# A change to a kernel

A Trainium2 kernel in raw Bass. Each change is traced through the code before it is run; then its result is given, and at the end why.

## The inputs

From the reference program:

~~~python
kernel_name = 'mk_conv_seq_d2_conv_nchw384_r2_936206'
~~~

The reference program's inputs, by name, type and shape:

~~~text
x: float32 [32, 192, 32, 32]
L0_conv_qkv_w: float32 [192, 576]
L0_conv_qkv_b: float32 [576]
L0_conv_proj_w: float32 [192, 192]
L0_conv_proj_b: float32 [192]
L0_conv_rel_bias: float32 [225, 12]
L0_conv_norm1_g: float32 [192]
L0_conv_norm1_b: float32 [192]
L0_conv_norm2_g: float32 [192]
L0_conv_norm2_b: float32 [192]
L0_conv_fc1_w: float32 [192, 768]
L0_conv_fc1_b: float32 [768]
L0_conv_fc2_w: float32 [768, 192]
L0_conv_fc2_b: float32 [192]
L1_conv_gamma1: float32 [192]
L1_conv_beta1: float32 [192]
L1_conv_w_qkv: float32 [192, 576]
L1_conv_b_qkv: float32 [576]
L1_conv_w_proj: float32 [192, 192]
L1_conv_b_proj: float32 [192]
L1_conv_gamma2: float32 [192]
L1_conv_beta2: float32 [192]
L1_conv_w_fc1: float32 [192, 768]
L1_conv_b_fc1: float32 [768]
L1_conv_w_fc2: float32 [768, 192]
L1_conv_b_fc2: float32 [192]
~~~

## The kernel

This version passes the check below. Parts that the changes do not touch are left out, as marked.

~~~python
from contextlib import ExitStack
import concourse.bass as bass
from concourse import mybir
F32 = mybir.dt.float32
F16 = mybir.dt.float16
BF16 = mybir.dt.bfloat16
ALU = mybir.AluOpType
ACT = mybir.ActivationFunctionType
AX = mybir.AxisListType
IMAGES, C, SIDE = 32, 192, 32
HEADS, HD = 12, 16
PAIRS = HEADS // 2
WS, SHIFT = 8, 4
WIN = WS * WS
TOK = 2 * WIN
TILES = SIDE * SIDE // TOK
LAYERS = 2
STEPS = LAYERS * TILES
GROUP = 4
PHASES = STEPS // GROUP
HID = 4 * C
HC = HID // 128
CB = 64
WSCALE = 64.0
UNSCALE = 1.0 / WSCALE
QSCALE = HD ** -0.5
VW = HD + 1
CREDIT = 4
FIRST, LAST = 4, 4 + STEPS
EPS = 1e-5
KINDS = 4
REGIONS = 4
def visit(n):
    layer, group = ((1, 1), (0, 1), (1, 0), (0, 0))[n // GROUP % PHASES]
    return layer, group * GROUP + n % GROUP
def visit_in_layer(n):
    layer, _ = visit(n)
    return (n + (0 if layer else GROUP)) // (2 * GROUP) * GROUP + n % GROUP
def mlp_phase(s):
    return (s - FIRST) // GROUP - 1, (s - FIRST) % GROUP
def window_pieces(t):
    i, jp = t // 2, t % 2
    rows = [(0, WS, WS * i + SHIFT)] if i < 3 else [(0, SHIFT, SIDE - SHIFT), (SHIFT, SHIFT, 0)]
    cols = [(0, 2, 0, WS, SHIFT)] if jp == 0 else [
        (0, 1, 0, WS, 2 * WS + SHIFT), (1, 1, 0, SHIFT, SIDE - SHIFT), (1, 1, SHIFT, SHIFT, 0)]
    return [(w0, nw, r0, nr, c0, nc, row, col) for r0, nr, row in rows for w0, nw, c0, nc, col in cols]
def box_pairs(t, tile_view, image_view):
    tv = tile_view.rearrange("p k (w r c) -> p k w r c", w=2, r=WS)
    iv = image_view.rearrange("p k (r c) -> p k r c", r=SIDE)
    out = []
    for w0, nw, r0, nr, c0, nc, row, col in window_pieces(t):
        if nw == 2:
            for k in range(2):
                out.append((tv[:, k, :, r0:r0 + nr, :],
                            iv[:, k, row:row + nr, col:col + 2 * WS].rearrange("p r (w c) -> p w r c", w=2)))
        else:
            out.append((tv[:, :, w0, r0:r0 + nr, c0:c0 + nc], iv[:, :, row:row + nr, col:col + nc]))
    return out
def swin_program(nc, x, layers, rel_bias, ident_in, q_mask_in, k_mask_in, out):
    H2 = C // 2
    with ExitStack() as ctx:
        def sb(name, shape, dt):
            return ctx.enter_context(nc.sbuf_tensor(name, shape, dt))
        def sem(name):
            return ctx.enter_context(nc.semaphore(name))
        banks = [ctx.enter_context(nc.psum_tensor(f"bank{i}", [128, 512], F32)) for i in range(4)]
        ps_s = ctx.enter_context(nc.psum_tensor("ps_s", [128, 2, 512], F32))
        ps_t = ctx.enter_context(nc.psum_tensor("ps_t", [128, 2, 512], F32))
        ps_tr, ps_o, ps_qk, ps_v = banks
        ps_tr16 = ps_tr[:, :].bitcast(F16)
        ps_o16 = ps_o[:, :].bitcast(F16)
        ps_t16 = [ps_t[:, i, :].bitcast(F16) for i in range(2)]
        ident = sb("ident", [128, 128], F32)
        ident16 = sb("ident16", [128, 128], F16)
        pair_ident = sb("pair_ident", [128, 128], F16)
        neg_ident = sb("neg_ident", [128, 128], BF16)
        bias_ones = sb("bias_ones", [128, TOK], F16)
        q_mask = sb("q_mask", [128, REGIONS], F32)
        k_mask = sb("k_mask", [128, KINDS + 1, REGIONS], F32)
        rel = sb("rel", [128, WIN, HEADS], F32)
        rel_t = sb("rel_t", [128, 2, PAIRS, WIN], F32)
        bias_tab = sb("bias_tab", [128, 2, PAIRS, WIN], F16)
        stage = sb("stage", [128, 2, 2, HID], F32)
        scaled = sb("scaled", [128, 2, HID], F32)
        cols = sb("cols", [128, LAYERS, 4, 2], F32)
        vcol = sb("vcol", [128, 2], F32)
        row = sb("row", [1, 5 * C], F32)
        rowsum = sb("rowsum", [1, 2 * C], F32)
        w_qkv = [sb(f"w_qkv{l}", [128, 4, 3 * C], F16) for l in range(LAYERS)]
        w_proj = [sb(f"w_proj{l}", [128, 4, C], F16) for l in range(LAYERS)]
        w_fc1 = [sb(f"w_fc1{l}", [128, 4, HID], F16) for l in range(LAYERS)]
        w_fc2 = [sb(f"w_fc2{l}", [128, 2, HC, C], F16) for l in range(LAYERS)]
        row16 = sb("row16", [1, 2 * C], F16)
        b_out = [sb(f"b_out{l}", [128, 2, C], F16) for l in range(LAYERS)]
        b_fc1 = [sb(f"b_fc1{l}", [128, HC], F32) for l in range(LAYERS)]
        x_img = sb("x_img", [H2, 2, SIDE * SIDE], F32)
        x_win = sb("x_win", [H2, 2, SIDE * SIDE], F32)
        y_img = sb("y_img", [H2, 2, SIDE * SIDE], F32)
        x_new = sb("x_new", [128, GROUP, C], F32)
        x_mid = sb("x_mid", [128, GROUP, C], F32)
        x_tok = sb("x_tok", [128, TILES, C], F32)
        bn6 = sb("bn6", [128, 2, 2, 6], F32)
        mv = sb("mv", [128, 2, 2, 2], F32)
        nmean = sb("nmean", [128, 2, 2], F32)
        vare = sb("vare", [128, 2, 2], F32)
        rstd = sb("rstd", [128, 2, 2], F32)
        half = sb("half", [128, 1], F32)
        spare = sb("spare", [1, 1], F32)
        xn = sb("xn", [128, 2, 2, C], F32)
        xs = sb("xs", [128, 2, 2, 2, C], F16)
        xt = sb("xt", [128, 2, 4, TOK], F16)
        ht = sb("ht", [128, 2, 3, GROUP * TOK], F16)
        qk = sb("qk", [128, 2, 2 * HEADS, 4, HD], F16)
        qt = sb("qt", [128, 2, PAIRS, TOK], F16)
        kt = sb("kt", [128, 2, PAIRS, TOK], F16)
        v_blk = sb("v_blk", [128, 2, 2, PAIRS, 2, 2, VW], F16)
        smax = sb("smax", [128, 2, 2, PAIRS], BF16)
        p_tok = sb("p_tok", [128, 2, PAIRS, 2, WIN], F32)
        pt = sb("pt", [128, 2, 2, PAIRS, TOK], F16)
        o_raw = sb("o_raw", [128, 2, HEADS, VW], F32)
        o_inv = sb("o_inv", [128, 2, HEADS], F32)
        o_tok = sb("o_tok", [128, 2, C], F32)
        os = sb("os", [128, 2, 2, C], F16)
        ot = sb("ot", [128, 2, 3, TOK], F16)
        hid = sb("hid", [128, 2, GROUP * TOK], F32)
        hid16 = sb("hid16", [128, 2, HC, GROUP * TOK], F16)
        const_in = [sem(f"const_in{i}") for i in range(3)]
        norm_in = [sem(f"norm_in{l}") for l in range(LAYERS)]
        w_in = [sem(f"w_in{j}") for j in range(4 * LAYERS)]
        folded = sem("folded")
        made = sem("made")
        dve_chain = sem("dve_chain")
        tables = sem("tables")
        pool_chain = sem("pool_chain")
        COUNT = {name: STEPS for name in (
            "bn1a bn1b bn1 ln1b ln1 hi1 lo1 tr1 xt_done qk_mm v_mm mask_set qk_hi qk_lo v_hi v_lo tqk q_evac "
            "k_evac s_mm max_done shift exp_done tp p_hi p_lo pv o_evac inv_done o_norm o_hi o_lo to ot_done "
            "pr resid1 bn2a bn2b bn2 ln2b ln2 hi2 lo2 tr2 ht_done fc2 resid2").split()}
        AHEAD = dict.fromkeys(COUNT, GROUP)
        COUNT |= {name: PHASES * HC for name in ("fc1", "gelu", "h_hi", "h_lo")}
        AHEAD |= {name: HC for name in ("fc1", "gelu", "h_hi", "h_lo")}
        COUNT |= {name: TILES for name in ("xtr", "x_in", "otr", "y_ready")}
        AHEAD |= {name: 0 for name in ("xtr", "x_in", "otr", "y_ready")}
        COUNT["exp_loaded"], AHEAD["exp_loaded"] = PHASES, 1
        S = {name: sem(name) for name in COUNT}
        x_loaded = sem("x_loaded")
        x_ordered = sem("x_ordered")
        y_stored = sem("y_stored")
        def when(eng, it, name, n):
            eng.wait_ge(S[name], it * COUNT[name] + (n + 1 + AHEAD[name] + CREDIT))
        def stream(n, which):
            layer, t = visit(n)
            return x_tok[:, t, :] if layer else (x_new, x_mid)[which][:, t % GROUP, :]
        def run(eng, slot):
            for s in range(-2 * GROUP, FIRST):
                slot(0, s, lambda n: n >= -GROUP)
            with eng.Fori(0, IMAGES) as it:
                for s in range(FIRST, LAST):
                    slot(it, s, lambda n: True)
            for s in range(LAST, STEPS + GROUP + 8):
                slot(IMAGES - 1, s, lambda n: n < STEPS + GROUP)
        def v_places(n, par, w, part):
            src = ps_v[w * WIN:(w + 1) * WIN, 0:C].rearrange("p (g a d) -> p g a d", a=2, d=HD)[:, :, par]
            return src, v_blk[par * 64:par * 64 + 64, n % 2, part, :, par, w, 0:HD]
        block = ctx.enter_context(nc.Block())
        A, B = slice(CB, C), slice(0, CB)
        @block.sync
        def _(sp):
            sp.sem_inc(y_stored, 16)
            span = 2 * WS - 1
            def twice(v, a, n):
                return bass.AP(tensor=v.tensor, offset=v.offset + a, ap=[[0, 2], [n, CB], [1, n]])
            def column(v, a):
                return v[a:a + 128].rearrange("(c a) -> c a", a=1)
            for l, L in enumerate(layers):
                for i, name in enumerate(("g1", "b1", "g2", "b2")):
                    sp.dma_start(cols[:, l, i, 0:1], column(L[name], CB)).then_inc(norm_in[l], 16)
                    sp.dma_start(cols[:, l, i, 1:2], twice(L[name], 0, 1)).then_inc(norm_in[l], 16)
                for k, (name, n) in enumerate((("wqkv", 3 * C), ("wproj", C), ("wfc1", HID), ("wfc2", 0))):
                    j = 4 * l + k
                    if j >= 2:
                        sp.wait_ge(made, j)
                    if n:
                        sp.dma_start(stage[:, j % 2, 0, 0:n], L[name][A, :]).then_inc(w_in[j], 16)
                        sp.dma_start(stage[:, j % 2, 1, 0:n], twice(L[name], 0, n)).then_inc(w_in[j], 16)
                    else:
                        sp.dma_start(stage[:, j % 2].rearrange("p a n -> p (a n)")[:, 0:HC * C]
                                     .rearrange("p (m c) -> p m c", m=HC),
                                     L[name].rearrange("(m p) c -> p m c", p=128)).then_inc(w_in[j], 16)
                    if k == 0:
                        for i, (bias, m) in enumerate((("bqkv", 3 * C), ("bproj", C), ("bfc2", C))):
                            o = (0, 3 * C, 4 * C)[i]
                            sp.dma_start(row[:, o:o + m], L[bias].rearrange("(a c) -> a c", a=1)).then_inc(w_in[j], 16)
                        sp.dma_start(vcol[:, 0:1], column(L["bqkv"], 2 * C + CB)).then_inc(w_in[j], 16)
                        sp.dma_start(vcol[:, 1:2], twice(L["bqkv"], 2 * C, 1)).then_inc(w_in[j], 16)
                    if k == 2:
                        sp.dma_start(b_fc1[l][:, :], L["bfc1"].rearrange("(m p) -> p m", p=128),
                                     allow_slow_non_contiguous=True).then_inc(w_in[j], 16)
                    if j == 0:
                        sp.dma_start(ident[:, :], ident_in).then_inc(const_in[0], 16)
                        sp.dma_start(x_img[:, :, :], x[0].rearrange("(k p) h w -> p k (h w)", k=2)).then_inc(x_loaded, 16)
                    if j == 1:
                        for w in range(2):
                            for qr in range(WS):
                                src = bass.AP(tensor=rel_bias.tensor, offset=rel_bias.offset + qr * span * HEADS,
                                              ap=[[HEADS, WS], [span * HEADS, WS], [1, WS * HEADS]])
                                p0 = w * WIN + qr * WS
                                sp.dma_start(rel[p0:p0 + WS, :, :].rearrange("p (a b) h -> p a (b h)", a=WS), src)\
                                    .then_inc(const_in[2], 16)
                        sp.dma_start(q_mask[:, :], q_mask_in).then_inc(const_in[1], 16)
                        sp.dma_start(k_mask[:, :, :], k_mask_in).then_inc(const_in[1], 16)
            def next_image(it):
                sp.wait_ge(x_ordered, 2 * it + 2)
                following = (it + 1) % IMAGES
                sp.dma_start(x_img[:, :, :], x[following if isinstance(it, int) else sp.snap(following)]
                             .rearrange("(k p) h w -> p k (h w)", k=2)).then_inc(x_loaded, 16)
            def store(image):
                sp.dma_start(out[image].rearrange("(k p) h w -> p k (h w)", k=2), y_img[:, :, :])\
                    .then_inc(y_stored, 16)
            next_image(0)
            with sp.Fori(1, IMAGES) as it:
                next_image(it)
                when(sp, it, "y_ready", GROUP - 1)
                store(sp.snap(it - 1))
            when(sp, IMAGES - 1, "y_ready", TILES + GROUP - 1)
            store(IMAGES - 1)
            sp.wait_ge(y_stored, 16 * (IMAGES + 1))
            sp.wait_ge(x_loaded, 16 * (IMAGES + 1))
        W_DMAS = [7, 2, 3, 1]
        @block.tensor
        def _(pe):
            mm = nc.tensor.matmul
            for name in ("tr1", "qk_mm", "v_mm", "tqk", "s_mm", "shift", "tp", "pv", "to", "pr", "tr2", "fc1", "fc2",
                         "xtr", "otr"):
                pe.sem_inc(S[name], CREDIT)
            for l in range(LAYERS):
                sA1, sB1 = cols[:, l, 1, 0:1], cols[0:CB, l, 1, 1:2]
                sA2, sB2 = cols[:, l, 3, 0:1], cols[0:CB, l, 3, 1:2]
                pe.wait_ge(norm_in[l], 16 * 8)
                pe.wait_ge(w_in[4 * l], 16 * W_DMAS[0])
                pe.wait_ge(made, 1 + 4 * l)
                mm(ps_qk[0:1, 0:2 * C], sA1, stage[:, 0, 0, 0:2 * C], start=True, stop=False)
                mm(ps_qk[0:1, 0:2 * C], sB1, stage[0:CB, 0, 1, 0:2 * C], start=False, stop=True)
                for j, cs in enumerate((slice(2 * C + CB, 3 * C), slice(2 * C, 2 * C + CB))):
                    m = cs.stop - cs.start
                    mm(ps_v[0:m, j:j + 1], stage[:, 0, 0, cs], sA1, start=True, stop=False)
                    last = mm(ps_v[0:m, j:j + 1], stage[0:CB, 0, 1, cs], sB1, start=False, stop=True)
                last.then_inc(folded, 1)
                pe.wait_ge(w_in[4 * l + 1], 16 * W_DMAS[1])
                pe.wait_ge(made, 2 + 4 * l)
                mm(ps_o[0:1, 0:C], vcol[:, 0:1], stage[:, 1, 0, 0:C], start=True, stop=False)
                mm(ps_o[0:1, 0:C], vcol[0:CB, 1:2], stage[0:CB, 1, 1, 0:C], start=False, stop=True).then_inc(folded, 1)
                pe.wait_ge(w_in[4 * l + 2], 16 * W_DMAS[2])
                for m in range(HC):
                    cs = slice(m * 128, (m + 1) * 128)
                    mm(ps_s[:, 0, m:m + 1], stage[:, 0, 0, cs], sA2, start=True, stop=False)
                    last = mm(ps_s[:, 0, m:m + 1], stage[0:CB, 0, 1, cs], sB2, start=False, stop=True)
                last.then_inc(folded, 1)
            pe.wait_ge(made, 1 + 4 * LAYERS)
            pe.wait_ge(tables, 1)
            def slot(it, s, live):
                def ge(name, n):
                    when(pe, it, name, n)
                def take_tr(reader, n):
                    ge(*tr_reader)
                    tr_reader[:] = [reader, n]
                def contract(dst, w, lhs_tile, n0, n1, last_block=1, bias=None):
                    if bias is not None:
                        mm(dst, bias_ones[:, :], bias, start=True, stop=False)
                    for i, (blk, part) in enumerate(((0, 0), (2, 0), (0, 1), (1, 2), (last_block, 3))):
                        last = mm(dst, lhs_tile(blk), w[:, part, n0:n1], start=(i == 0 and bias is None), stop=(i == 4))
                    return last
                def transpose3(dst16, src):
                    nc.tensor.transpose(dst16[:, 0:TOK], src[:, 0, A], ident16[:, :])
                    for part in range(2):
                        nc.tensor.transpose(dst16[part * CB:(part + 1) * CB, TOK:2 * TOK], src[:, part, B], ident16[:, :])
                    return nc.tensor.transpose(dst16[:, 2 * TOK:3 * TOK], src[:, 1, A], ident16[:, :])
                def x_transpose(n):
                    layer, t = visit(n)
                    take_tr("x_in", visit_in_layer(n))
                    if t % GROUP == 0:
                        pe.wait_ge(x_ordered, 2 * (it + (n + GROUP) // STEPS) + t // GROUP + 1)
                    for k in range(2):
                        last = nc.tensor.transpose(ps_tr[:, k * H2:(k + 1) * H2], x_win[:, k, t * TOK:(t + 1) * TOK],
                                                   ident[0:H2, 0:H2])
                    last.then_inc(S["xtr"], 1)
                def norm1_transpose(n):
                    take_tr("xt_done", n)
                    if s == FIRST:
                        ge("y_ready", -1)
                    ge("lo1", n)
                    transpose3(ps_tr16, xs[:, 0, n % 2]).then_inc(S["tr1"], 1)
                def qk_product(n):
                    layer, t = visit(n)
                    ge("resid1", n - 4)
                    ge("xt_done", n)
                    contract(ps_qk[:, 0:2 * C], w_qkv[layer], lambda b: xt[:, n % 2, b, :], 0, 2 * C,
                             last_block=3).then_inc(S["qk_mm"], 1)
                def v_product(n):
                    layer, t = visit(n)
                    if in_v is not None:
                        ge("resid2", in_v)
                    else:
                        ge("v_lo", n - 1)
                    contract(ps_v[:, 0:C], w_qkv[layer], lambda b: xt[:, n % 2, b, :], 2 * C, 3 * C)\
                        .then_inc(S["v_mm"], 1)
                def qk_transpose(n):
                    ge("p_lo", n - 2)
                    ge("qk_lo", n)
                    ge("mask_set", n)
                    for qk_half in range(2):
                        for g in range(PAIRS):
                            h = qk_half * HEADS + 2 * g
                            last = nc.tensor.transpose(ps_t16[qk_half][:, g * TOK:(g + 1) * TOK],
                                                       qk[:, n % 2, h:h + 2].rearrange("p h s d -> p (h s d)"),
                                                       ident16[:, :])
                    last.then_inc(S["tqk"], 1)
                def scores(n):
                    layer, t = visit(n)
                    p, place = mlp_phase(n)
                    if place == 0 and p >= -1:
                        ge("gelu", p * HC + HC - 1)
                    ge("exp_done", n - 1)
                    ge("q_evac", n)
                    ge("k_evac", n)
                    if layer == 0:
                        for par in range(2):
                            mm(ps_s[:, par, 0:PAIRS * WIN], pair_ident[:, :], bias_tab[:, par, :, :],
                               start=True, stop=False, skip_group_check=True)
                    else:
                        pe.nop(nofuse=True)
                    for g in range(PAIRS):
                        for w in range(2):
                            for par in range(2):
                                rows = slice(par * 64, par * 64 + 64)
                                tok = slice(w * WIN, (w + 1) * WIN)
                                last = mm(ps_s[w * WIN:(w + 1) * WIN, par, g * WIN:(g + 1) * WIN],
                                          qt[rows, n % 2, g, tok], kt[rows, n % 2, g, tok],
                                          start=(layer == 1 and g == 0), stop=False, skip_group_check=True)
                    last.then_inc(S["s_mm"], 1)
                def shift_scores(n):
                    ge("max_done", n)
                    for par in range(2):
                        last = mm(ps_s[:, par, 0:PAIRS * WIN].rearrange("p (g k) -> p g k", g=PAIRS), neg_ident[:, :],
                                  smax[:, n % 2, par, :].unsqueeze(2).broadcast_to([128, PAIRS, WIN]),
                                  start=False, stop=True, skip_group_check=True)
                    last.then_inc(S["shift"], 1)
                def p_transpose(n):
                    if not live(n + 1):
                        ge("p_lo", n - 1)
                    ge("exp_done", n)
                    for g in range(PAIRS):
                        last = nc.tensor.transpose(ps_t[:, g // 3, (g % 3) * TOK:(g % 3 + 1) * TOK],
                                                   p_tok[:, n % 2, g].rearrange("p a k -> p (a k)"), ident[:, :])
                    last.then_inc(S["tp"], 1)
                def pv_product(n):
                    ge("ot_done", n - 1)
                    ge("v_lo", n)
                    ge("p_lo", n)
                    for g in range(PAIRS):
                        for i, (ps, vs) in enumerate(((0, 0), (0, 1), (1, 0))):
                            last = mm(ps_o[:, g * 4 * VW:(g + 1) * 4 * VW], pt[:, n % 2, ps, g, :],
                                      v_blk[:, n % 2, vs, g].rearrange("p a w d -> p (a w d)"),
                                      start=(i == 0), stop=(i == 2))
                    last.then_inc(S["pv"], 1)
                def o_transpose(n):
                    q, at = mlp_phase(s - 1)
                    if q >= -1 and at == 1:
                        ge("resid2", q * GROUP + 1)
                    ge("o_lo", n)
                    transpose3(ps_o16, os[:, n % 2]).then_inc(S["to"], 1)
                def projection(n):
                    layer, t = visit(n)
                    if live(n + 3):
                        ge("qk_lo", n + 3)
                    else:
                        ge("resid1", n - 1)
                    ge("ot_done", n)
                    contract(ps_qk[:, 0:C], w_proj[layer], lambda b: ot[:, n % 2, b, :], 0, C, bias=b_out[layer][:, 0, :])\
                        .then_inc(S["pr"], 1)
                def norm2_transpose(n):
                    take_tr("ht_done", n)
                    ge("lo2", n)
                    transpose3(ps_tr16, xs[:, 1, n % 2]).then_inc(S["tr2"], 1)
                def hidden(m):
                    layer, _ = visit(p * GROUP)
                    u = p * HC + m
                    if m == 0:
                        ge("ht_done", p * GROUP + GROUP - 1)
                        ge("exp_done", min(s - 1, end))
                    if m >= 2:
                        ge("gelu", u - 2)
                    for i, (part, blk) in enumerate(((0, 0), (0, 2), (1, 0), (2, 1), (3, 1))):
                        last = mm(ps_s[:, u % 2, :], w_fc1[layer][:, part, m * 128:(m + 1) * 128],
                                  ht[:, p % 2, blk, :], start=(i == 0), stop=(i == 4))
                    last.then_inc(S["fc1"], 1)
                def mlp_out(n, bank):
                    layer, t = visit(n)
                    tok = slice((t % GROUP) * TOK, (t % GROUP + 1) * TOK)
                    if n % GROUP == 0:
                        ge("h_lo", p * HC + HC - 1)
                    mm(bank[:, 0:C], bias_ones[:, :], b_out[layer][:, 1, :], start=True, stop=False)
                    for m in range(HC):
                        for i, (hs, ws) in enumerate(((0, 0), (0, 1), (1, 0))):
                            last = mm(bank[:, 0:C], hid16[:, hs, m, tok], w_fc2[layer][:, ws, m, :],
                                      start=False, stop=(m == HC - 1 and i == 2))
                    last.then_inc(S["fc2"], 1)
                def y_transpose(n):
                    layer, t = visit(n)
                    take_tr("y_ready", visit_in_layer(n))
                    ge("resid2", n)
                    for k in range(2):
                        last = nc.tensor.transpose(ps_tr[0:H2, k * TOK:(k + 1) * TOK], x_tok[:, t, k * H2:(k + 1) * H2],
                                                   ident[:, :])
                    last.then_inc(S["otr"], 1)
                p, place = mlp_phase(s)
                end = STEPS + GROUP - 1
                mlp = p >= -1
                hid_slot, out_slot = mlp and place == 0, mlp and place > 0
                in_v = p * GROUP + (0, 0, 2, 3)[place] if out_slot else None
                last_block = out_slot and visit(p * GROUP)[0] == 1
                x_due = live(s + 4) and visit(s + 4)[0] == 0
                if live(s):
                    qk_product(s)
                if live(s + 1):
                    norm1_transpose(s + 1)
                if hid_slot:
                    if live(s - 3):
                        o_transpose(s - 3)
                    hidden(0)
                    hidden(1)
                if out_slot:
                    ge("v_lo", min(s - 1, end))
                    if s - 1 > end:
                        ge("resid2", in_v - 1)
                    mlp_out(in_v, ps_v)
                    if last_block and place == 2:
                        y_transpose(p * GROUP + 1)
                if live(s - 3) and not hid_slot:
                    o_transpose(s - 3)
                if live(s):
                    qk_transpose(s)
                if live(s - 2) and not hid_slot:
                    pv_product(s - 2)
                if hid_slot:
                    for m in range(2, HC):
                        if m == 4 and live(s - 4):
                            norm2_transpose(s - 4)
                        hidden(m)
                if x_due:
                    x_transpose(s + 4)
                if live(s - 2) and hid_slot:
                    pv_product(s - 2)
                if live(s - 3):
                    projection(s - 3)
                if live(s):
                    scores(s)
                    v_product(s)
                if not hid_slot:
                    if live(s - 4):
                        norm2_transpose(s - 4)
                if live(s - 1):
                    p_transpose(s - 1)
                if out_slot and place == 1:
                    ge("o_evac", min(s - 2, end))
                    if s - 2 > end:
# ... lines 467 to 470 left out
                if live(s):
                    shift_scores(s)
            tr_reader = ["x_in", -1]
            run(pe, slot)
        @block.scalar
        def _(act):
# ... lines 477 to 480 left out
            act.wait_ge(made, 1 + 4 * LAYERS)
            def slot(it, s, live):
                def ge(name, n):
                    when(act, it, name, n)
                def x_evac(n):
                    ge("xtr", visit_in_layer(n))
                    copy(stream(n, 0), ps_tr[:, 0:C], ACT.Copy).then_inc(S["x_in"], 1)
                def norm2_hi(n):
                    ge("ln2", n)
                    ge("tr2", n - 2)
                    copy(xs[:, 1, n % 2, 0, :], xn[:, 1, n % 2, :], ACT.Copy).then_inc(S["hi2"], 1)
                def xt_evac(n):
                    ge("tr1", n)
                    copy(xt[:, n % 2, 0:3].rearrange("p b t -> p (b t)"), ps_tr16[:, 0:3 * TOK], ACT.Copy)
                    copy(xt[0:CB, n % 2, 3, :], ps_tr16[0:CB, TOK:2 * TOK], ACT.Copy)\
                        .then_inc(S["xt_done"], 1)
                def ht_evac(n):
                    ge("tr2", n)
                    copy(ht[:, n // GROUP % 2, :, (n % GROUP) * TOK:(n % GROUP + 1) * TOK],
                         ps_tr16[:, 0:3 * TOK].rearrange("p (b t) -> p b t", b=3), ACT.Copy).then_inc(S["ht_done"], 1)
                def qk_hi(n):
                    ge("qk_mm", n)
                    for i, places in enumerate((slice(0, 2), slice(0, 3, 2))):
                        src = ps_qk[:, i * C:(i + 1) * C].rearrange("p (h d) -> p h d", d=HD).unsqueeze(2)
                        last = copy(qk[:, n % 2, i * HEADS:(i + 1) * HEADS, places, :],
                                    src.broadcast_to([128, HEADS, 2, HD]), ACT.Copy, scale=UNSCALE)
                    last.then_inc(S["qk_hi"], 1)
                def v_hi(n):
                    ge("v_mm", n)
                    for par in range(2):
                        for w in range(2):
                            src, dst = v_places(n, par, w, 0)
                            last = copy(dst, src, ACT.Copy, scale=UNSCALE)
                    last.then_inc(S["v_hi"], 1)
                def k_evac(n):
                    ge("tqk", n)
                    copy(kt[:, n % 2].rearrange("p g t -> p (g t)"), ps_t16[1][:, 0:PAIRS * TOK], ACT.Copy)\
                        .then_inc(S["k_evac"], 1)
                def exp(n):
                    ge("shift", n)
                    nc.scalar.activation(p_tok[:, n % 2].rearrange("p g a k -> p a g k"),
                                         ps_s[:, :, 0:PAIRS * WIN].rearrange("p a (g k) -> p a g k", g=PAIRS),
                                         ACT.Exp).then_inc(S["exp_done"], 1)
                def p_hi(n):
                    ge("tp", n)
                    copy(pt[:, n % 2, 0].rearrange("p (b g) t -> p b (g t)", b=2), ps_t[:, :, 0:3 * TOK], ACT.Copy)\
                        .then_inc(S["p_hi"], 1)
                def o_evac(n):
                    ge("pv", n)
                    for w in range(2):
                        rows = slice(w * WIN, (w + 1) * WIN)
                        src = ps_o[rows, 0:4 * PAIRS * VW].rearrange("p (h w d) -> p h w d", w=2, d=VW)[:, :, w]
                        last = copy(o_raw[rows, n % 2], src, ACT.Copy)
                    last.then_inc(S["o_evac"], 1)
                def gelu(m):
                    layer, _ = visit(p * GROUP)
                    u = p * HC + m
                    ge("fc1", u)
                    ge("h_lo", u - 2)
                    nc.scalar.activation(hid[:, u % 2, :], ps_s[:, u % 2, :], ACT.Gelu, bias=b_fc1[layer][:, m:m + 1],
                                         scale=UNSCALE).then_inc(S["gelu"], 1)
                def load_exp():
                    ge("exp_loaded", p - 1)
                    nc.scalar.activation(spare[:, :], half[0:1, :], ACT.Exp).then_inc(S["exp_loaded"], 1)
                def y_evac(n):
                    layer, t = visit(n)
                    ge("otr", visit_in_layer(n))
                    if t == 0:
                        act.wait_ge(y_stored, it * 16 + 16)
                    tile = ps_tr[0:H2, 0:2 * TOK].rearrange("p (k t) -> p k t", k=2)
                    for win, img in box_pairs(t, tile, y_img[:, :, :]):
                        last = copy(img, win, ACT.Copy)
                    last.then_inc(S["y_ready"], 1)
# ... lines 554 to 603 left out
        def _(dve):
# ... lines 605 to 609 left out
            def link(ins):
                steps[0] += 1
                ins.then_inc(dve_chain, 1)
                dve.wait_ge(dve_chain, steps[0])
# ... lines 614 to 631 left out
            def split(hi, lo, src):
                link(v.tensor_copy(hi, src))
                link(v.tensor_tensor(lo, src, hi, ALU.subtract))
            def make_weight(w, place, n, gain, q_cols=0):
                for ab in range(2):
                    for c0, c1, s in ((0, q_cols, WSCALE * QSCALE), (q_cols, n, WSCALE)):
                        if c1 > c0:
                            src, dst = stage[:, place, ab, c0:c1], scaled[:, ab, c0:c1]
                            if gain is None:
                                link(v.tensor_scalar(dst, src, s, None, ALU.mult))
                            else:
                                link(v.tensor_scalar(dst, src, gain[:, ab:ab + 1], s, ALU.mult, ALU.mult))
                    split(w[:, 2 * ab, 0:n], w[:, 2 * ab + 1, 0:n], scaled[:, ab, 0:n])
            for l in range(LAYERS):
# ... lines 646 to 675 left out
                v.tensor_tensor(b_out[l][32:33, :, :].rearrange("p a c -> p (a c)"), rowsum[:, :], row16[:, :],
                                ALU.subtract).then_inc(made, 1)
            def slot(it, s, live):
                def ge(name, n):
                    when(dve, it, name, n)
                def statistics(n, which):
                    a = "12"[which]
                    layer, _ = visit(n)
                    if which == 1:
                        ge("resid1", n)
                    elif layer == 0:
                        ge("x_in", visit_in_layer(n))
                    elif n >= STEPS - GROUP or s >= FIRST:
                        ge("resid2", n - 3 * GROUP)
                    v.bn_stats(bn6[:, which, n % 2, :], stream(n, which)).then_inc(S[f"bn{a}a"], 1)
                def mean_variance(n, which):
                    a = "12"[which]
                    ge(f"bn{a}a", n)
                    dve.nop(nofuse=True)
                    v.bn_aggr(mv[:, which, n % 2, :], bn6[:, which, n % 2, :]).then_inc(S[f"bn{a}b"], 1)
                def centre(n, which):
                    a, r = "12"[which], n % 2
                    ge(f"bn{a}b", n)
                    ge(("hi1", "ln2")[which], n - 2)
                    dve.nop(nofuse=True)
                    v.tensor_scalar(nmean[:, which, r:r + 1], mv[:, which, r, 0:1], -1.0, None, ALU.mult)
                    v.tensor_scalar(vare[:, which, r:r + 1], mv[:, which, r, 1:2], EPS, None, ALU.add)\
                        .then_inc(S["bn" + a], 1)
                def norm_lo(n):
                    ge("hi2", n)
                    v.tensor_tensor(xs[:, 1, n % 2, 1, :], xn[:, 1, n % 2, :], xs[:, 1, n % 2, 0, :],
                                    ALU.subtract).then_inc(S["lo2"], 1)
                def qk_lo(n):
                    ge("qk_hi", n)
                    for i, place in enumerate((2, 1)):
                        heads = slice(i * HEADS, (i + 1) * HEADS)
                        last = v.scalar_tensor_tensor(
                            out=qk[:, n % 2, heads, place, :],
                            in0=ps_qk[:, i * C:(i + 1) * C].rearrange("p (h d) -> p h d", d=HD), scalar=UNSCALE,
                            in1=qk[:, n % 2, heads, 0, :], op0=ALU.mult, op1=ALU.subtract)
                    last.then_inc(S["qk_lo"], 1)
                def v_lo(n):
                    ge("v_hi", n)
                    for par in range(2):
                        for w in range(2):
                            src, dst = v_places(n, par, w, 1)
                            last = v.scalar_tensor_tensor(out=dst, in0=src, scalar=UNSCALE,
                                                          in1=v_places(n, par, w, 0)[1],
                                                          op0=ALU.mult, op1=ALU.subtract)
                    last.then_inc(S["v_lo"], 1)
                def q_evac(n):
                    ge("tqk", n)
                    v.tensor_copy(qt[:, n % 2].rearrange("p g t -> p (g t)"), ps_t16[0][:, 0:PAIRS * TOK])\
                        .then_inc(S["q_evac"], 1)
                def row_max(n):
                    ge("s_mm", n)
                    v.tensor_reduce(smax[:, n % 2], ps_s[:, :, 0:PAIRS * WIN].rearrange("p a (g k) -> p a g k", g=PAIRS),
                                    AX.X, ALU.max).then_inc(S["max_done"], 1)
                def p_lo(n):
                    ge("p_hi", n)
                    v.tensor_tensor(pt[:, n % 2, 1].rearrange("p (b g) t -> p b (g t)", b=2), ps_t[:, :, 0:3 * TOK],
                                    pt[:, n % 2, 0].rearrange("p (b g) t -> p b (g t)", b=2), ALU.subtract)\
                        .then_inc(S["p_lo"], 1)
                def inverse_sums(n):
                    ge("o_evac", n)
                    v.reciprocal(o_inv[:, n % 2, :], o_raw[:, n % 2, :, HD]).then_inc(S["inv_done"], 1)
                def ot_evac(n):
                    ge("to", n)
                    v.tensor_copy(ot[:, n % 2].rearrange("p b t -> p (b t)"), ps_o16[:, 0:3 * TOK])\
                        .then_inc(S["ot_done"], 1)
                def residual(n, src, out, old, product, done):
                    ge(product, n)
                    v.scalar_tensor_tensor(out=out, in0=src, scalar=UNSCALE, in1=old,
                                           op0=ALU.mult, op1=ALU.add).then_inc(S[done], 1)
                def attention_residual(n):
                    residual(n, ps_qk[:, 0:C], stream(n, 1), stream(n, 0), "pr", "resid1")
                def mlp_residual(n, bank):
                    residual(n, bank[:, 0:C], x_tok[:, visit(n)[1], :], stream(n, 1), "fc2", "resid2")
                def hidden_lo(m):
                    u = p * HC + m
                    ge("gelu", u)
                    ge("h_hi", u)
                    v.tensor_tensor(hid16[:, 1, m, :], hid[:, u % 2, :], hid16[:, 0, m, :], ALU.subtract)\
                        .then_inc(S["h_lo"], 1)
# ... lines 760 to 811 left out
        def _(pool):
# ... lines 813 to 815 left out
            def order_tile(t):
                for win, img in box_pairs(t, x_win[:, :, t * TOK:(t + 1) * TOK], x_img[:, :, :]):
                    last = g_.tensor_scalar(win, img, 1.0, 0.0, ALU.mult, ALU.add)
                if t % GROUP == GROUP - 1:
                    last.then_inc(x_ordered, 1)
            ORDERED = {4: (0, 1), 5: (2, 3), 12: (4, 5, 6), 13: (7,)}
            def order_tiles(it, s):
                if ORDERED[s][0] % GROUP == 0:
                    when(pool, it, "xtr", ORDERED[s][0] + GROUP - 1)
                if s == FIRST:
                    pool.wait_ge(x_loaded, it * 16 + 32)
                pool.nop(nofuse=True)
                for t in ORDERED[s]:
                    order_tile(t)
# ... lines 830 to 833 left out
            def link(ins):
                steps[0] += 1
                ins.then_inc(pool_chain, 1)
                pool.wait_ge(pool_chain, steps[0])
# ... lines 838 to 852 left out
            pool.wait_ge(made, 1 + 4 * LAYERS)
            def slot(it, s, live):
                def ge(name, n):
                    when(pool, it, name, n)
                def set_mask(n):
                    layer, t = visit(n)
                    kind = 2 * (t // 2 == 3) + t % 2 if layer == 0 else KINDS
                    ge("tqk", n - 2)
                    pool.nop(nofuse=True)
                    g_.tensor_scalar(qk[:, n % 2, HEADS:2 * HEADS, 3, 0:REGIONS],
                                     k_mask[:, kind, :].unsqueeze(1).broadcast_to([128, HEADS, REGIONS]),
                                     1.0, 0.0, ALU.mult, ALU.add).then_inc(S["mask_set"], 1)
                def scale(n, which):
                    a, r = "12"[which], n % 2
                    ge("bn" + a, n)
                    pool.nop(nofuse=True)
                    g_.tensor_tensor(rstd[:, which, r:r + 1], vare[:, which, r:r + 1], half[:, :], ALU.pow)\
                        .then_inc(S[f"ln{a}b"], 1)
                def apply(n, which):
                    a, r = "12"[which], n % 2
                    ge(f"ln{a}b", n)
                    ge("lo" + a, n - 2)
                    pool.nop(nofuse=True)
                    g_.tensor_scalar(xn[:, which, r, :], stream(n, which), nmean[:, which, r:r + 1],
                                     rstd[:, which, r:r + 1], ALU.add, ALU.mult).then_inc(S["ln" + a], 1)
                    if which == 0:
                        ge("tr1", n - 2)
                        pool.nop(nofuse=True)
                        g_.tensor_scalar(xs[:, 0, r, 0, :], stream(n, 0), nmean[:, 0, r:r + 1], rstd[:, 0, r:r + 1],
                                         ALU.add, ALU.mult).then_inc(S["hi1"], 1)
                def o_norm(n):
                    ge("inv_done", n)
                    for dst, done in ((o_tok[:, n % 2, :], "o_norm"), (os[:, n % 2, 0, :], "o_hi")):
                        g_.tensor_tensor(dst.rearrange("p (h d) -> p h d", d=HD), o_raw[:, n % 2, :, 0:HD],
                                         o_inv[:, n % 2, :].unsqueeze(2).broadcast_to([128, HEADS, HD]), ALU.mult)\
                            .then_inc(S[done], 1)
                def o_lo(n):
                    ge("o_hi", n)
                    g_.tensor_tensor(os[:, n % 2, 1, :], o_tok[:, n % 2, :], os[:, n % 2, 0, :], ALU.subtract)\
                        .then_inc(S["o_lo"], 1)
                def norm1_lo(n):
                    ge("hi1", n)
                    g_.tensor_tensor(xs[:, 0, n % 2, 1, :], xn[:, 0, n % 2, :], xs[:, 0, n % 2, 0, :],
                                     ALU.subtract).then_inc(S["lo1"], 1)
                def hidden_hi(m):
                    u = p * HC + m
                    ge("gelu", u)
                    pool.nop(nofuse=True)
                    g_.tensor_scalar(hid16[:, 0, m, :], hid[:, u % 2, :], 1.0, 0.0, ALU.mult, ALU.add)\
                        .then_inc(S["h_hi"], 1)
# ... lines 903 to 929 left out
                if s in ORDERED:
                    order_tiles(it, s)
            run(pool, slot)
_BLOCKS = [
# ... lines 934 to 940 left out
def _constants(np):
# ... lines 942 to 944 left out
    q_mask[np.arange(TOK), np.tile(2 * (r >= SHIFT) + (c >= SHIFT), 2)] = 1.0
# ... lines 946 to 956 left out
def kernel(**inputs):
    import numpy as _np
    import concourse.bacc as _bacc
    from concourse import mybir as _mybir
    from concourse.bass_utils import run_bass_kernel_spmd as _run
    nc = _bacc.Bacc("TRN2", target_bir_lowering=False, num_devices=1)
    ident, q_mask, k_mask = _constants(_np)
    given = {k: inputs[k] for k in inputs} | {"const_ident": ident, "const_q_mask": q_mask, "const_k_mask": k_mask}
    arrays, args = {}, {}
    for name, a in given.items():
        a = _np.ascontiguousarray(a)
        arrays[f"in_{name}_dram"] = a
        args[name] = nc.dram_tensor(f"in_{name}_dram", a.shape, _mybir.dt.from_np(a.dtype), kind="ExternalInput").ap()
    out = nc.dram_tensor("out_0_dram", (IMAGES, C, SIDE, SIDE), _mybir.dt.float32, kind="ExternalOutput").ap()
# ... lines 971 to 976 left out
~~~

## The check

Each version is built for the chip and then run in the instruction-level simulator with its race detector on. The run must end, and the outputs must be finite and agree with the reference within bounds. A version can fail by a data race, a semaphore race, a deadlock, NaN or inf, wrong values, a read of memory that it has not written, or a refusal by the build. The simulator fills memory that was never written with NaN and refuses most reads of bytes that still belong to an earlier tile.

## Change 1, to the kernel above

~~~diff
--- before.py
+++ after.py
@@ -154,7 +154,7 @@
         def run(eng, slot):
             for s in range(-2 * GROUP, FIRST):
                 slot(0, s, lambda n: n >= -GROUP)
-            with eng.Fori(0, IMAGES) as it:
+            for it in range(IMAGES):
                 for s in range(FIRST, LAST):
                     slot(it, s, lambda n: True)
             for s in range(LAST, STEPS + GROUP + 8):
@@ -212,7 +212,7 @@
             def next_image(it):
                 sp.wait_ge(x_ordered, 2 * it + 2)
                 following = (it + 1) % IMAGES
-                sp.dma_start(x_img[:, :, :], x[following if isinstance(it, int) else sp.snap(following)]
+                sp.dma_start(x_img[:, :, :], x[following if isinstance(it, int) else (following)]
                              .rearrange("(k p) h w -> p k (h w)", k=2)).then_inc(x_loaded, 16)
             def store(image):
                 sp.dma_start(out[image].rearrange("(k p) h w -> p k (h w)", k=2), y_img[:, :, :])\
@@ -221,7 +221,7 @@
             with sp.Fori(1, IMAGES) as it:
                 next_image(it)
                 when(sp, it, "y_ready", GROUP - 1)
-                store(sp.snap(it - 1))
+                store((it - 1))
             when(sp, IMAGES - 1, "y_ready", TILES + GROUP - 1)
             store(IMAGES - 1)
             sp.wait_ge(y_stored, 16 * (IMAGES + 1))
~~~

### Trace

1. The hunks.
- Hunk 1: `run` now uses `for it in range(IMAGES)` in place of `eng.Fori`. Every caller of `run` gets 32 traced copies of slots 4..19, with `it` a plain int. It touches the waits in `S` made in those slots, plus Python state kept between slots.
- Hunk 2: `x[...]` in `next_image` takes `(following)` without `sp.snap`. It touches the DRAM source of `x_img`.
- Hunk 3: `store((it - 1))` without `snap`. It touches the DRAM destination of `y_img`.

2. Do the wait numbers survive as ints? `when` waits for `it * COUNT[name] + (n + 1 + AHEAD[name] + CREDIT)`. For a 16-step semaphore at it=0, n=0 this is 0+1+4+4 = 9; at it=1, n=0 it is 25; at it=31, n=15 it is 520. For `fc1`, COUNT is 4*6 = 24, so the largest wait is near 31*24+24+6+4 = 778. These are the same numbers the registers held. Direct uses such as `it * 16 + 16` on `y_stored` also give the same value, so the arithmetic itself is unchanged.

3. Does any state outlive a slot while it is traced? Yes: `tr_reader = ["x_in", -1]` is set before `run(pe, slot)`. `take_tr` does `ge(*tr_reader)` and then `tr_reader[:] = [reader, n]`. The stored `n` is relative to the image in which it was stored, but `ge` adds the current `it`.

4. The prologue into it=0. At s=3, `mlp_phase(3)` is (-2, 3), so `mlp` is false and no `y_transpose` runs. `x_due` needs `visit(7)`: 7//4=1 gives layer 0, so `x_transpose(7)` runs, then `norm2_transpose(-1)` leaves `["ht_done", -1]`. At it=0, s=4, `norm1_transpose(5)` waits for `ht_done` >= 0+(-1+1+4+4) = 8. With the Fori, the body was traced once, so this entry gave it*16+8 on every trip: 24 at it=1, which is the last `ht_done` of image 0. That was correct.

5. The end of it=0, unrolled. At s=19, `mlp_phase(19)` is (2, 3) and `visit(8)` is layer 1, so `last_block` is true. `norm1_transpose(20)` stores `["xt_done", 20]`; `visit(23)` is layer 0, so `x_transpose(23)` stores `["x_in", 15]`; `norm2_transpose(15)` stores `["ht_done", 15]`. Lines 467 to 470 are left out and may hold a `y_transpose`; in that case the entry becomes `y_ready` with an index for n in 8..11, which `visit_in_layer` maps to 4..7.

6. The first take at it=1, s=4. `qk_product(4)` passes, then `norm1_transpose(5)` calls `take_tr`, whose `ge(*tr_reader)` is evaluated with it=1.
- With `["ht_done", 15]`: the wait is 16+15+1+4+4 = 40. The 40th count follows `norm2_transpose(15)` of image 1, because `ht_evac` waits on `tr2` for it. That transpose sits at it=1, s=19 on the same PE queue, behind this wait. By now PE has issued `norm2_transpose` only through n=15 of image 0, so `ht_done` can reach only 24.
- With `["y_ready", 7]`: the wait is 8+7+1+0+4 = 20. Image 0 brings the count only to 4+8 = 12, matching the explicit `ge("y_ready", -1)` at 8+0+4 = 12. The missing eight need `otr` from later PE transposes. With index 4 the wait is 17, still above 12.
Either reading blocks PE for ever.

7. Could another engine raise these counts? `ht_done` is incremented in `ht_evac` and `y_ready` in `y_evac`; both wait for PE's `tr2` or `otr`. PE executes its stream in order and a wait holds what follows. Nothing printed frees it.

8. Do the removed snaps matter earlier? `wait_ge` already takes unsnapped expressions in `it`, and expressions are lowered to registers. Whether indexing a DRAM AP accepts `(it + 1) % IMAGES` bare is not stated by the Trainium skill. Values would be the same: following 2..31 then 0, and store 0..30. A build refusal remains a small possibility.

9. Weighing. No wait is lost: over-waiting on these counts cannot open a race, and image 0 runs as before. The circular wait at it=1, s=4 is certain on every schedule once the kernel builds, and no output check comes before it. The forecast is a deadlock on PE at the start of the second image.

Verdict before the run: it deadlocks (chance of passing: 4 in 100).

### Result

The version deadlocked.

~~~text
DeadlockException: Deadlock detected!
simulate(): machine quiescent with 10 timeline(s) still parked — deadlock:
  Core 0: ACT waits for PE, PE waits for ACT.
  The program has branches, so an instruction said to be still to come may never run.
  Core 0: ACT is stuck at I-76883 (Activation, kernel.py:494): tr1 (Sem125) is 29 and must be >= 30. PE I-3399 (Matmult, kernel.py:277) would add 1, but comes 4 instructions after I-3395, where PE is stuck; 495 more instructions would add to it.
  Core 0: PE is stuck at I-3395 (EventSemaphore, just before kernel.py:274): y_ready (Sem172) is 12 and must be >= 20. ACT I-77073 (Activation, kernel.py:552) would add 1, but comes 126 instructions after I-76883, where ACT is stuck; 251 more instructions would add to it.
  Core 0: PL is stuck at I-119713 (EventSemaphore, just before kernel.py:901): gelu (Sem166) is 28 and must be >= 29. ACT I-76887 (Activation, kernel.py:540) would add 1, but comes 4 instructions after I-76883, where ACT is stuck; 755 more instructions would add to it.
  Core 0: DVE is stuck at I-94687 (TensorCopy, kernel.py:744): to (Sem150) is 25 and must be >= 26. PE I-3404 (Matmult, kernel.py:277) would add 1, but comes
~~~

## Trying a fix

Step 6 found it: the stored `["y_ready", 7]`, read with it=1, makes PE's wait 8+7+1+0+4 = 20, while Sem172 stands at 12; ACT's missing `tr1`, 29 of 30, follows. The entry must carry the `it` of its own image.

~~~diff
--- before.py
+++ after.py
@@ -263,6 +263,6 @@
                     when(pe, it, name, n)
                 def take_tr(reader, n):
-                    ge(*tr_reader)
-                    tr_reader[:] = [reader, n]
+                    when(pe, *tr_reader)
+                    tr_reader[:] = [it, reader, n]
                 def contract(dst, w, lhs_tile, n0, n1, last_block=1, bias=None):
                     if bias is not None:
@@ -471,5 +471,5 @@
                 if live(s):
                     shift_scores(s)
-            tr_reader = ["x_in", -1]
+            tr_reader = [0, "x_in", -1]
             run(pe, slot)
         @block.scalar
~~~

The first take of image 1 now waits for `y_ready` at 12, which is reached; within an image every wait is unchanged. The earlier `ht_done` wait was already made by a preceding take on the same queue, so `ps_tr` stays protected. The risk left is a second fault after image 0: the unsnapped DRAM indices in the sync loop, or state kept in left-out lines. The build accepted the indices, so both look small. Chance of passing: 90 in 100.

The patched version passed the check.

The run confirms the stored `it` for the check; the patched version was not run on a chip. The patch cures the fault: the take waits for its own image's count, with no order added beyond the reader's. The unroll stays whole. That the earlier `ht_done` take precedes the stored `y_ready` entry rests on left-out lines. The bare indices in the sync loop passed along with the rest; no run tested them alone.

## Why change 1 failed

An image-relative index has to be paired with its own image; the rule comes from the code, where `when` multiplies the `it` it is given by the image's count. Under `Fori` the body was traced once, so slot 4 always saw the prologue's entry, and `ge("y_ready", -1)` supplied the wait for the previous trip's last output tile. A chip would hang too (not run), since the wait cannot be met in either queue's order.

The trace in hindsight. The forecast was right. Step 6 decided it, building on the stored state found in step 3. Steps 5 and 6 left the entry open between `ht_done` and `y_ready`, because lines 467 to 470 are left out; the message settles it as the index 7 reading. Both readings block, so the result did not rest on the unseen lines. Step 8's doubt about a build refusal is settled too. The patched version then ran all images with the bare expressions in the sync loop, and its outputs agreed with the reference.

To carry over. When a hardware loop whose body was traced once is unrolled in Python, look for Python state that lives across iterations. Recompute the first wait of the second iteration with the stored index and the new loop value.
